# A change to a kernel

A Trainium2 kernel in raw Bass. Each change is traced through the code before it is run; then its result is given, and at the end why.

## The inputs

From the reference program:

~~~python
kernel_name = 'mk_recurrent_d1_jaxref_r4_b70172'
_drawn_inputs = setup_inputs
def setup_inputs(seed: int=0):
    np.random.seed(seed)
    _w = jnp.asarray
    def _L0_attn_setup():
        import jax, jax.numpy as jnp
        import numpy as np
        NUM_HEADS = 16
        key = jax.random.key(seed)
        ks = jax.random.split(key, 11)
        B, S, D = (4, 256, 256)
        M = 128
        hd = D // NUM_HEADS
        s = 0.02
        return {'x': jax.random.normal(ks[0], (B, S, D), jnp.float32), 'Wq': jax.random.normal(ks[1], (D, D), jnp.float32) * s, 'bq': jax.random.normal(ks[2], (D,), jnp.float32) * s, 'Wk': jax.random.normal(ks[3], (D, D), jnp.float32) * s, 'bk': jax.random.normal(ks[4], (D,), jnp.float32) * s, 'Wv': jax.random.normal(ks[5], (D, D), jnp.float32) * s, 'bv': jax.random.normal(ks[6], (D,), jnp.float32) * s, 'Wo': jax.random.normal(ks[7], (D, D), jnp.float32) * s, 'bo': jax.random.normal(ks[8], (D,), jnp.float32) * s, 'rel_k': jax.random.normal(ks[9], (2 * M + 1, hd), jnp.float32), 'rel_v': jax.random.normal(ks[10], (2 * M + 1, hd), jnp.float32)}
    _L0_attn_in = _L0_attn_setup()
    def _L0_ffn_setup():
        import jax, jax.numpy as jnp
        import numpy as np
        D = 256
        H = 1024
        E = 8
        B, N = (2, 512)
        key = jax.random.key(seed)
        ks = jax.random.split(key, 5)
        x = jax.random.normal(ks[0], (B, N, D), dtype=jnp.float32)
        W1 = jax.random.normal(ks[1], (E, D, H), dtype=jnp.float32) / np.sqrt(D)
        W2 = jax.random.normal(ks[2], (E, H, D), dtype=jnp.float32) / np.sqrt(H)
        Wg = jax.random.normal(ks[3], (D, E), dtype=jnp.float32) / np.sqrt(D)
        bg = jax.random.normal(ks[4], (E,), dtype=jnp.float32) * 0.01
        return {'x': x, 'W1': W1, 'W2': W2, 'Wg': Wg, 'bg': bg}
    _L0_ffn_in = _L0_ffn_setup()
    _d = {'L0_attn_x': _L0_attn_in['x'], 'L0_attn_Wq': _L0_attn_in['Wq'], 'L0_attn_bq': _L0_attn_in['bq'], 'L0_attn_Wk': _L0_attn_in['Wk'], 'L0_attn_bk': _L0_attn_in['bk'], 'L0_attn_Wv': _L0_attn_in['Wv'], 'L0_attn_bv': _L0_attn_in['bv'], 'L0_attn_Wo': _L0_attn_in['Wo'], 'L0_attn_bo': _L0_attn_in['bo'], 'L0_attn_rel_k': _L0_attn_in['rel_k'], 'L0_attn_rel_v': _L0_attn_in['rel_v'], 'L0_ffn_W1': _L0_ffn_in['W1'], 'L0_ffn_W2': _L0_ffn_in['W2'], 'L0_ffn_Wg': _L0_ffn_in['Wg'], 'L0_ffn_bg': _L0_ffn_in['bg']}
    _x0 = _d['L0_attn_x']
    _d['L0_attn_x'] = jax.random.normal(jax.random.fold_in(jax.random.key(seed), 1), (2, 2048, 256), dtype=_x0.dtype)
    del _x0
    return _d
def setup_inputs(seed=0):
    import zlib
    import numpy as np
    out = dict(_drawn_inputs(seed))
    spreads = {}
    factors = {'L0_attn_Wq': 4.998,
     'L0_attn_bq': 8.0,
     'L0_attn_Wk': 8.0,
     'L0_attn_bk': 64.0,
     'L0_attn_Wv': 8.0,
     'L0_attn_bv': 25.07,
     'L0_attn_bo': 7.984,
     'L0_attn_rel_k': 4.4,
     'L0_ffn_bg': 7.518}
    for name, (base, spread) in spreads.items():
        noise = np.random.default_rng([zlib.crc32(name.encode()), seed]).standard_normal(out[name].shape)
        drawn = base * np.exp(spread * noise) if base else spread * noise
        out[name] = jnp.asarray(drawn.astype(out[name].dtype))
    for name, factor in factors.items():
        out[name] = (out[name] * factor).astype(out[name].dtype)
    return out
~~~

## The kernel

This version passes the check below. Parts that the changes do not touch are left out, as marked.

~~~python
from contextlib import ExitStack
import concourse.bass as bass
from concourse import mybir
F32 = mybir.dt.float32
BF16 = mybir.dt.bfloat16
I32 = mybir.dt.int32
ALU = mybir.AluOpType
ACT = mybir.ActivationFunctionType
AX_X = mybir.AxisListType.X
P = 128
B, S, D = 2, 2048, 256
HEADS, HD = 16, 16
NBH = HEADS * B
NB = S // P
TILES = B * S // P
DC = D // P
M = 128
NE, FF = 8, 1024
FC = FF // P
XT = TILES + NE - 1
RING = 3
# ... lines 22 to 35 left out
CH = 4
CW = S // CH
LAG_R = 14
LAG_T = 18
# ... lines 40 to 50 left out
def wait(eng, sem, value):
    if not (isinstance(value, int) and value <= 0):
        eng.wait_ge(sem, value)
def chain(eng, sem):
    count = [0]
# ... lines 56 to 60 left out
def project(nc, io, dram, con, lg_all, pos_i, expert_i):
# ... lines 62 to 69 left out
    with ExitStack() as ctx:
        def sb(name, shape, dt):
            return ctx.enter_context(nc.sbuf_tensor(name, shape, dt))
        def sem(name):
            return ctx.enter_context(nc.semaphore(name))
# ... lines 75 to 93 left out
        tp = [ctx.enter_context(nc.psum_tensor(f"tp{i}", [P, 512], F32)) for i in range(2)]
        pq = [ctx.enter_context(nc.psum_tensor(f"pq{i}", [P, 512], F32)) for i in range(2)]
        pv = [ctx.enter_context(nc.psum_tensor(f"pv{i}", [P, 512], F32)) for i in range(2)]
# ... lines 97 to 100 left out
        before = sb("before", [P, P], BF16)
# ... lines 102 to 159 left out
        with nc.Block() as block:
            @block.sync
            def _(sp):
# ... lines 163 to 180 left out
                for slot in range(len(KTERM)):
                    sp.dma_start(con["rel_k"][slot * HD:(slot + 1) * HD, :], rk_terms[:, KTERM[slot], :]).then_inc(rk_out, 16)
# ... lines 183 to 196 left out
            def _(pool):
# ... lines 198 to 200 left out
                for m in (con["ident"], con["ident_bf"]):
                    pool.affine_select(out=m[:, :], in_=m[:, :], compare_op=ALU.not_equal, fill=1.0, base=0,
                                       pattern=[[-1, P]], channel_multiplier=1).then_inc(ident_set, 1)
                pool.iota(iota_i[:, :], pattern=[[1, XT]], base=0, channel_multiplier=0).then_inc(iota_set, 1)
# ... lines 205 to 207 left out
                pool.affine_select(out=before[:, :], in_=before[:, :], compare_op=ALU.is_gt, fill=0.0, base=0,
                                   pattern=[[1, P]], channel_multiplier=-1).then_inc(tri_set, 1)
                v_pairs = dram["v"].rearrange("(h b) p i d -> b p h (i d)", b=B)
                for b in range(B):
# ... lines 212 to 215 left out
                    pool.wait_ge(vg_evac, NB * (b + 1))
                    pool.dma_start(v_pairs[b], v_all[:, :, NB * b:NB * (b + 1), :].rearrange("p h t d -> p h (t d)")).then_inc(v_out, 16)
                pool.wait_ge(v_out, 16 * B)
            @block.vector
            def _(dve):
                v = nc.vector
                def relative_keys():
# ... lines 223 to 229 left out
                    v.tensor_tensor(rk_terms[:, 2, :], rkT[:, :], rk_terms[:, 1, :], ALU.subtract).then_inc(rk_split, 1)
                link = chain(dve, norm_link)
                def variance(tiles):
# ... lines 233 to 243 left out
                    v.tensor_tensor(vr, vr, tm, ALU.add).then_inc(var_ready, 1)
                def inverse(part, tiles):
# ... lines 246 to 250 left out
                    link(v.tensor_scalar(tm, tm, -0.5, 1.5, ALU.mult, ALU.add))
                    link(v.tensor_tensor(rs, rs, tm, ALU.mult))
                def normalise(c, half, out_count):
                    wait(dve, tr_mm, c * CT - CT)
                    wait(dve, xn_out[half], out_count)
                    for k in range(CT):
                        t = c * CT + k
                        v.tensor_scalar(xn[half][:, k, :], x_all[:, bass.ds(t, 1), :].rearrange("p t d -> p (t d)"), mean[:, bass.ds(t, 1)],
                                        rstd[:, bass.ds(t, 1)], ALU.subtract, ALU.mult).then_inc(xn_ready, 1)
                def first_rests(c, half):
                    for u in range(4):
                        dve.wait_ge(qk_evac, c * 4 + u + 1)
                        v.tensor_tensor(qf[half][u][:, :], qf[half][u][:, :], terms[half][u][:, 0, :], ALU.subtract).then_inc(rest_ready, 1)
                def third_terms(c, half):
                    for u in range(4):
                        dve.wait_ge(second_ready, c * 4 + u + 1)
                        v.tensor_tensor(terms[half][u][:, 2, :], qf[half][u][:, :], terms[half][u][:, 1, :], ALU.subtract).then_inc(split_done, 1)
                def values(c):
                    for k in range(CT):
                        t = c * CT + k
                        dve.wait_ge(vg_mm, t + 1)
                        v.tensor_tensor(v_all[:, :, bass.ds(t, 1), :].rearrange("p h t d -> p h (t d)"),
                                        pv[k % 2][:, 0:D].rearrange("p (h d) -> p h d", h=HEADS),
                                        bvg[:, 0:D].rearrange("p (h d) -> p h d", h=HEADS), ALU.add)
                        v.tensor_tensor(lg_all[:, bass.ds(t, 1), :].rearrange("p t e -> p (t e)"), pv[k % 2][:, D:D + NE],
                                        bvg[:, D:D + NE], ALU.add).then_inc(vg_evac, 1)
# ... lines 277 to 300 left out
                def over(ap, shape, axis):
                    return ap.unsqueeze(axis).to_broadcast(shape)
# ... lines 303 to 305 left out
                v.tensor_scalar(iota_e[:, :], iota_f[:, 0:NE], -float(NE), None, ALU.add)
                v.tensor_scalar(iota_c[:, :], iota_f[:, 0:TILES], float(P), None, ALU.mult)
                link(v.tensor_reduce(top[:, :], lg_all[:, :, :], AX_X, ALU.max))
                link(v.tensor_tensor(eq[:, :, :], lg_all[:, :, :], over(top[:, :], TE, 2), ALU.is_ge))
                link(v.tensor_tensor(eq[:, :, :], eq[:, :, :], over(iota_e[:, :], TE, 1), ALU.mult))
# ... lines 311 to 317 left out
                while k < TILES:
                    v.tensor_copy(cum[1 - a][:, 0:k, :], cum[a][:, 0:k, :])
                    link(v.tensor_tensor(cum[1 - a][:, k:, :], cum[a][:, k:, :], cum[a][:, 0:TILES - k, :], ALU.add))
# ... lines 321 to 323 left out
                link(v.tensor_reduce(nt[:, :], more[:, :, :], AX_X, ALU.add))
                link(v.tensor_copy(end[0][:, :], nt[:, :]))
                b, k = 0, 1
                while k < NE:
                    v.tensor_copy(end[1 - b][:, 0:k], end[b][:, 0:k])
                    link(v.tensor_tensor(end[1 - b][:, k:], end[b][:, k:], end[b][:, 0:NE - k], ALU.add))
                    b, k = 1 - b, 2 * k
                link(v.tensor_tensor(first[:, :], end[b][:, :], nt[:, :], ALU.subtract))
                link(v.tensor_scalar(first[:, :], first[:, :], float(P), None, ALU.mult))
                link(v.tensor_tensor(base[:, :, :], cum[a][:, :, :], tot[:, :, :], ALU.subtract))
                link(v.tensor_tensor(base[:, :, :], base[:, :, :], pr[:, 0, :].rearrange("p (t e) -> p t e", e=NE), ALU.add))
                link(v.tensor_tensor(base[:, :, :], base[:, :, :], over(first[:, :], TE, 1), ALU.add))
                link(v.tensor_tensor(base[:, :, :], base[:, :, :], oh[:, :, :], ALU.mult))
                link(v.tensor_reduce(posf[:, :], base[:, :, :], AX_X, ALU.add))
# ... lines 338 to 340 left out
                link(v.tensor_scalar(posf[:, :], posf[:, :], float(XT), None, ALU.mult))
                link(v.scalar_tensor_tensor(posf[:, :], rowf[:, :], 1.0 - P * XT, posf[:, :], ALU.mult, ALU.add))
# ... lines 343 to 345 left out
                link(v.tensor_reduce(expf[:, :], past[:, :, :], AX_X, ALU.add))
# ... lines 347 to 391 left out
            def _(pe):
                def turn(c, half):
                    for k in range(CT):
                        pe.wait_ge(xn_ready, c * CT + k + 1)
                        wait(pe, xT_evac, c * CT + k - 1)
                        for d in range(DC):
                            mm = nc.tensor.transpose(tp[k % 2][:, d * P:(d + 1) * P], xn[half][:, k, d * P:(d + 1) * P], con["ident"][:, :])
                        mm.then_inc(tr_mm, 1)
                def queries_keys(c, half):
                    pe.wait_ge(xT_evac, c * CT + CT)
                    for u in range(4):
                        w = wq if u < 2 else wk
                        wait(pe, qk_evac, c * 4 + u - 1)
                        for d in range(DC):
                            mm = nc.tensor.matmul(pq[u % 2][:, :], w[:, d, (u % 2) * P:(u % 2 + 1) * P], xT[half][:, d, :],
                                                  start=(d == 0), stop=(d == DC - 1))
                        mm.then_inc(qk_mm, 1)
                def values(c, half):
                    for k in range(CT):
                        wait(pe, vg_evac, c * CT + k - 1)
                        for d in range(DC):
                            mm = nc.tensor.matmul(pv[k % 2][:, 0:D + NE], xT[half][:, d, k * P:(k + 1) * P], wvg[:, d, :],
                                                  start=(d == 0), stop=(d == DC - 1))
                        mm.then_inc(vg_mm, 1)
# ... lines 416 to 436 left out
def attend(nc, io, dram, con, pos_i, slots_filled, wo, bo, attn):
    with ExitStack() as ctx:
        def sb(name, shape, dt):
            return ctx.enter_context(nc.sbuf_tensor(name, shape, dt))
        def sem(name):
            return ctx.enter_context(nc.semaphore(name))
        def two(name, shape, dt):
            return [sb(f"{name}{i}", shape, dt) for i in range(2)]
        q_front = two("q_front", [ROWS, S], BF16)
        k_front = two("k_front", [ROWS, S], BF16)
        q_back = two("q_back", [ALLROWS, S], BF16)
        k_left = two("k_left", [ALLROWS, S], BF16)
        k_right = two("k_right", [ALLROWS, S], BF16)
        rel = two("rel", [P, CH, WIN], F32)
# ... lines 451 to 463 stand in the diff
        negm = two("negm", [P, NB], F32)
        neg_scale = sb("neg_scale", [P, 1], F32)
        rel_ends = two("rel_ends", [P, NB, 3], F32)
        sh = sb("sh", [P, CH, 2], F32)
        shb = two("shb", [P, CH, 32], BF16)
        shT = sb("shT", [P, CH, 32], BF16)
        rden = sb("rden", [P, NB], F32)
        zero = sb("zero", [P, CH, 2], F32)
        empty = sb("empty", [P, XT, 2], I32)
        tok_i = sb("tok_i", [P, TILES, 2], I32)
        outT = pwin_T[:, 0, S - CW:S]
        v_raw = pwin_T[:, 1, S - CW:S - CW + NB * HD].rearrange("p (i d) -> p i d", d=HD)
# ... lines 476 to 478 left out
        prel = ctx.enter_context(nc.psum_tensor("prel", [P, 512], F32))
        pband = ctx.enter_context(nc.psum_tensor("pband", [P, 512], F32))
# ... lines 481 to 483 left out
        const_set = sem("const_set")
# ... lines 485 to 506 left out
        band_ready = sem("band_ready")
        prob_out = [sem(f"prob_out{r}") for r in range(4)]
        win_in = [sem(f"win_in{i}") for i in range(2)]
        st_mm = sem("st_mm")
        exp_done = sem("exp_done")
        pv_done = sem("pv_done")
        bandT_mm = sem("bandT_mm")
# ... lines 514 to 521 stand in the diff
        den_ready = sem("den_ready")
        norm_done = sem("norm_done")
        tok_set = sem("tok_set")
        slots_set = sem("slots_set")
        x_copied = sem("x_copied")
        wo_in = sem("wo_in")
        class Step:
            def __init__(self, hb, off):
                self.dn, self.s = divmod(off, NB)
                self.hb = hb
                self.par = self.dn % 2
                self.head = hb + self.dn // 2
                self.n = hb * 2 + self.dn
                self.r, self.g = divmod(self.s, CH)
                self.valid = not isinstance(hb, int) or 0 <= self.n < NBH
            def count(self, per, more):
                return self.sum(2 * per, self.dn * per + more)
            def count2(self, per, more):
                return self.sum(per, self.dn // 2 * per + more)
            def sum(self, per, more):
                return self.hb * per + more if more else (self.hb - 1) * per + per
# ... lines 543 to 546 left out
        def loop(step):
            for hb in range(HEADS):
                for off in range(-NB if at_start(hb) else 0, 2 * NB + (LAG_O if at_end(hb) else 0)):
                    step(hb, off)
        def pieces(j, g, gap_right, gap_left):
            blocks = range(CH * g, CH * g + CH)
            sel = dict(right=[i for i in blocks if i <= j - gap_right], left=[i for i in blocks if i >= j + gap_left])
            return [(kind, (at[0] - CH * g) * P, (at[-1] + 1 - CH * g) * P) for kind, at in sel.items() if at]
        def far_pieces(j, g):
            return pieces(j, g, 2, 2)
        def all_pieces(j, g):
            return pieces(j, g, 0, 1)
# ... lines 559 to 565 stand in the diff
                def step(hb, off):
                    if at_start(hb) and off == 1 - NB:
                        sp.dma_start(rv_ends[:, 0, :], io["rel_v"][0, :].partition_broadcast(P)).then_inc(const_in, 16)
                        sp.dma_start(rv_ends[:, 1, :], io["rel_v"][2 * M, :].partition_broadcast(P)).then_inc(const_in, 16)
                        sp.wait_ge(const_set, 1)
                        sp.dma_start(rv_win[:, 0, 0:HD], io["rel_v"][0:M, :]).then_inc(const_in, 16)
                        sp.dma_start(rv_win[:, 1, 0:HD], io["rel_v"][M:2 * M, :]).then_inc(const_in, 16)
                        sp.wait_ge(const_set, CONSTS + 3)
                    if off % NB == 0:
                        x = Step(hb, off + NB)
                        if x.valid:
                            wait(sp, s1_mm, x.count(64, -64))
                            load_stack(q_front[x.par], q_tab, 0, x, qf_in[x.par])
                            load_stack(k_front[x.par], k_tab, 1, x, kf_in[x.par])
                    if off % NB == 2:
                        x = Step(hb, off)
                        if x.valid:
                            wait(sp, st_mm, x.count(64, -64))
                            load_stack(q_back[x.par], q_tab, 0, x, back_in[x.par])
                            load_stack(k_left[x.par], k_tab, 1, x, back_in[x.par])
                            load_stack(k_right[x.par], k_tab, 1, x, back_in[x.par])
# ... lines 587 to 593 stand in the diff
                        sp.dma_start(dram["x_s"][off * P:(off + 1) * P, 0, :], x_tok[off * P:(off + 1) * P, :]).then_inc(x_copied, 16)
                    if hb == 2 and off == 2:
                        sp.dma_start(wo[:, :, :], io["woT"].rearrange("(c p) n -> p c n", p=P)).then_inc(wo_in, 16)
                        sp.dma_start(bo[:, :], io["bo"].partition_broadcast(P)).then_inc(wo_in, 16)
                    if off % CH != 1:
                        return
                    y = Step(hb, off - 9)
                    if y.valid:
                        sp.wait_ge(band_ready, y.count(16, 4 * y.r + 4))
                        wait(sp, win_in[y.r % 2], y.count(32, 16 * (y.r // 2 + 1) - 32))
                        sp.dma_start(dram["band_p"][y.par, 4 * y.r:4 * y.r + 4].rearrange("s p w -> p s w"),
                                     band[y.par][:, 4 * y.r:4 * y.r + 4, :]).then_inc(prob_out[y.r], 16)
                    x = Step(hb, off + LAG_R - 7)
                    r = x.r
                    if x.valid:
                        sp.wait_ge(rel_out[r], x.count(16, 16))
                        wait(sp, bandT_mm, x.count(16, min(4 * r + 5, NB) - 32))
                        wait(sp, prob_out[r], x.count(16, -16))
                        s0, s1 = 4 * r + (r == 0), 4 * r + 4 - (r == 3)
                        sp.dma_start(band[x.par][:, s0:s1, :], sheared(dram["rel"], x.par, s0, s1 - s0, WIN, WIN - 1, P, BAND)).then_inc(rel_in[x.par][r], 16)
                        if r == 0:
                            sp.dma_start(band[x.par][:, 0, P:BAND], sheared(dram["rel"], x.par, 0, 1, WIN, WIN - 1, 2 * P, BAND - P)[:, 0, :]).then_inc(rel_in[x.par][r], 16)
                        if r == 3:
                            sp.dma_start(band[x.par][:, NB - 1, 0:BAND - P], sheared(dram["rel"], x.par, NB - 1, 1, WIN, WIN - 1, P, BAND - P)[:, 0, :]).then_inc(rel_in[x.par][r], 16)
                    z = Step(hb, off - 13)
                    if z.valid:
                        sp.wait_ge(prob_out[z.r], z.count(16, 16))
                        wait(sp, winT_mm, z.count(16, 4 * z.r + 4 - 8))
                        sp.dma_start(pwin[z.r % 2][:, :, :], sheared(dram["band_p"], z.par, 4 * z.r, 4, BAND, BAND + 1, 0, NEARW)).then_inc(win_in[z.r % 2], 16)
                    x = Step(hb, off + LAG_R - 3)
                    r = x.r
                    if x.valid:
                        sp.wait_ge(sides_done, x.count(4, r + 1))
                        wait(sp, rel_in[x.par][r], x.count2(32 if r in (0, 3) else 16, 0))
                        sp.dma_start(dram["rel"][x.par, 4 * r:4 * r + 4].rearrange("s p w -> p s w"), rel[r % 2][:, :, :]).then_inc(rel_out[r], 16)
# ... lines 629 to 631 left out
                def load_stack(stack, t, of_keys, x, loaded):
                    row = 0
                    for n in RUNS:
                        first = (TERMS - n) * HD if of_keys else 0
                        sp.dma_start(stack[row:row + n * HD, :], t[x.head, first:first + n * HD, x.par * S:(x.par + 1) * S]).then_inc(loaded, 16)
                        row += n * HD
                def sheared(t, par, s, count, width, step_p, first, length):
                    return bass.AP(tensor=t.tensor, offset=t.offset + (par * NB + s) * P * width + first,
# ... lines 640 to 644 left out
            def _(pool):
                pool.memset(rv_win[:, :, :], 0.0).then_inc(const_set, 1)
                pool.memset(zero[:, :, :], 0.0).then_inc(const_set, 1)
                pool.memset(part[:, :, :, :], LOWEST).then_inc(const_set, 1)
                for p in range(2):
                    pool.memset(rel_ends[p][:, :, :], 0.0).then_inc(const_set, 1)
                    pool.memset(shb[p][:, :, :], 0.0).then_inc(const_set, 1)
                    pool.memset(rel[p][:, :, 0:1], 0.0).then_inc(const_set, 1)
                    pool.memset(band[p][:, 0, 0:P], 0.0).then_inc(const_set, 1)
                    pool.memset(band[p][:, NB - 1, BAND - P:BAND], 0.0).then_inc(const_set, 1)
                    for v in (v_far[0][p], v_far[1][p]):
# ... lines 656 to 682 stand in the diff
                            pool.wait_ge(v_built, q.count(1, 1))
                        if hb == 0:
                            pool.wait_ge(slots_set, 16)
                        rows = q_back[q.par][ROWS:ALLROWS, q.r * CW:(q.r + 1) * CW].rearrange("p (g b c) -> p b g c", g=CH, b=P // 32)
                        for b in range(P // 32):
                            if b > 0:
                                pool.wait_ge(rows_link, q.count(12, 3 * q.r + b))
# ... lines 690 to 702 stand in the diff
                        k = y.count(20, 5 * y.r)
                        four = slice(4 * y.r, 4 * y.r + 4)
                        t = shb[y.r % 2][:, :, 0:SHIFTS].rearrange("p g (k t) -> p g k t", k=2)
                        pool.wait_ge(rmax_ready, g + 1)
                        wait(pool, rows_tp, y.count(4, y.r - 1))
                        nc.gpsimd.tensor_tensor(sh[:, :, :], rel_ends[y.par][:, four, 0:2],
                                                rmax[y.par][:, four].unsqueeze(2).to_broadcast([P, CH, 2]), ALU.subtract).then_inc(shift_link, 1)
# ... lines 710 to 712 left out
                        nc.gpsimd.tensor_tensor(sh[:, :, :], sh[:, :, :], t[:, :, :, 0], ALU.subtract).then_inc(shift_link, 1)
# ... lines 714 to 716 left out
                        nc.gpsimd.tensor_tensor(sh[:, :, :], sh[:, :, :], t[:, :, :, 1], ALU.subtract).then_inc(shift_link, 1)
                        pool.wait_ge(shift_link, k + 5)
                        copied(t[:, :, :, 2], sh[:, :, :]).then_inc(shift_ready, 1)
                        wait(pool, band_ready, y.count(16, 4 * y.r + 4 - 32))
                        nc.gpsimd.tensor_tensor(negm[y.par][:, four], rmax[y.par][:, four], neg_scale[:, 0:1].to_broadcast([P, CH]),
                                                ALU.mult).then_inc(negm_ready, 1)
                    x = Step(hb, off + LAG_R - 3)
                    if off % CH == 1 and x.valid:
                        pool.wait_ge(r_evac, x.count(16, 4 * x.r + 4))
                        ends = rel[x.r % 2][:, :, M:M + RELS:RELS - 1]
                        copied(rel_ends[x.par][:, 4 * x.r:4 * x.r + 4, 0:2], ends).then_inc(ends_done, 1)
                        sides = rel[x.r % 2][:, :, :].rearrange("p g (b w) -> p g b w", w=M)[:, :, 0:4:3, 1:M]
                        nc.gpsimd.tensor_tensor(sides, ends.unsqueeze(3).to_broadcast([P, CH, 2, M - 1]), zero_sides, ALU.add).then_inc(sides_done, 1)
                    z = Step(hb, off)
                    if off % NB == 9 and z.valid:
                        pool.wait_ge(v_in, z.count(16, 16))
                        wait(pool, all_pv, z.count(1, -1))
                        for k in range(2):
                            ins = nc.gpsimd.tensor_tensor(v_far[k][z.par][:, :, 0:HD], v_raw,
                                                          rv_ends[:, k, :].unsqueeze(1).to_broadcast([P, NB, HD]), ALU.add)
                        ins.then_inc(v_built, 1)
                    if at_start(hb) and off == 0:
                        pool.iota(empty[:, :, 0].rearrange("p (a r) -> p a r", r=RING), pattern=[[0, XT // RING], [P, RING]], base=TILES * P,
                                  channel_multiplier=1).then_inc(tok_set, 1)
                        pool.iota(empty[:, :, 1], pattern=[[0, XT]], base=0, channel_multiplier=0).then_inc(tok_set, 1)
                        for k in range(2):
                            pool.iota(tok_i[:, :, k], pattern=[[P, TILES]], base=0, channel_multiplier=1).then_inc(tok_set, 1)
                        pool.wait_ge(tok_set, 4)
                        pool.dma_start(dram["slots"].rearrange("(p t) k -> p t k", p=P), empty[:, :, :]).then_inc(slots_set, 16)
                    first = 2 * NB + 3
# ... lines 747 to 755 left out
            def _(pe):
                def step(hb, off):
                    a = Step(hb, off)
                    t = Step(hb, off - LAG_T)
                    x = Step(hb, off + LAG_R)
                    w = Step(hb, off - LAG_T - 1)
                    o = Step(hb, off - LAG_O)
                    ended = Step(hb, off - LAG_T - 2)
                    def turn_back():
                        pe.wait_ge(out_evac, o.count(1, 1))
                        wait(pe, norm_done, o.count(1, 0))
                        wait(pe, r_evac, x.count(16, x.s + 1) if x.valid else NBH * 16)
                        for r in range(CH):
                            mm = nc.tensor.transpose(prel[:, r * P:(r + 1) * P], pwin_T[:, 0, S - CW + r * P:S - CW + (r + 1) * P], con["ident"][:, :])
# ... lines 770 to 779 stand in the diff
                        return mm
                    def turn_band():
                        bl = band_blocks(t.s)
                        pe.wait_ge(band_ready, t.count(16, bl[-1] + 1))
                        wait(pe, bandT_evac, t.count(16, t.s))
                        for i in bl:
                            b = t.s - i + 1
                            mm = nc.tensor.transpose(pband[:, (i - t.s + 1) * P:(i - t.s + 2) * P], band[t.par][:, i, b * P:(b + 1) * P], con["ident"][:, :])
                        mm.then_inc(bandT_mm, 1)
                    def key_values():
# ... lines 790 to 793 left out
                        pe.wait_ge(bandT_evac, w.count(16, w.s + 1))
                        values = dict(right=v_far[1][w.par], left=v_far[0][w.par])
                        for nth in range(2):
                            for g in range(CH):
                                ps = all_pieces(w.s, g)
                                if nth < len(ps):
                                    kind, c0, c1 = ps[nth]
                                    mm = weighted(g, c0, c1, values[kind][:, w.s, :], probs_T[w.s % 2][:, g * CW + c0:g * CW + c1],
                                                  first=(w.s == 0 and nth == 0))
                        mm.then_inc(pv_done, 1)
                    if t.valid and t.s == 0:
                        if at_start(hb) and t.n == 0:
                            pe.wait_ge(shift_set, 8)
                            pe.wait_ge(const_set, CONSTS + 3)
                        pe.wait_ge(back_in[t.par], t.count2(144, 144))
                        pe.wait_ge(rows_copied, t.count(4, 3))
                    for u in range(CH):
                        if a.valid:
                            if a.s == 0 and u == 0:
                                pe.wait_ge(qf_in[a.par], a.count2(48, 48))
                                pe.wait_ge(kf_in[a.par], a.count2(48, 48))
                            wait(pe, s1_used, a.count(64, 4 * a.s + u - 1))
                            nc.tensor.matmul(ps1[u % 2][:, :], q_front[a.par][:, a.s * P:(a.s + 1) * P], k_front[a.par][:, u * CW:(u + 1) * CW],
                                             start=True, stop=True).then_inc(s1_mm, 1)
                        if t.valid:
                            wait(pe, exp_done, t.count(64, 4 * t.s + u - 1))
                            if t.s == 0 and u == CH - 1:
                                pe.wait_ge(rows_copied, t.count(4, 4))
                            for kind, c0, c1 in far_pieces(t.s, u):
                                k = dict(right=k_right, left=k_left)[kind][t.par]
# ... lines 824 to 832 stand in the diff
                            wait(pe, r_evac, x.count(16, x.s))
                            if t.s == LAG_O - LAG_T:
                                wait(pe, norm_done, t.count(1, 0))
                            nc.tensor.matmul(prel[:, 0:RELS], q_front[x.par][:, x.s * P:(x.s + 1) * P], con["rel_k"][:, :], start=True, stop=True).then_inc(r_mm, 1)
                        if u == (2 if w.s == 0 else 1) and w.valid:
# ... lines 838 to 851 stand in the diff
                        mm.then_inc(winT_mm, 1)
                loop(step)
            @block.vector
            def _(dve):
                for p in range(2):
                    nc.vector.memset(k_left[p][ROWS:ALLROWS, :], 0.0).then_inc(shift_set, 1)
# ... lines 858 to 862 left out
                dve.wait_ge(const_set, CONSTS + 3)
                def step(hb, off):
                    a = Step(hb, off)
                    i = a.s
                    w = Step(hb, off - LAG_T - 1)
                    last = Step(hb, off - 1)
                    shifted = Step(hb, off - 5)
# ... lines 870 to 874 left out
                    def add_relative():
                        dve.wait_ge(max_link, links + 1)
                        dve.wait_ge(ends_done, last.count(4, last.r + 1))
                        nc.vector.tensor_tensor(lm[:, :, :], lm[:, :, :], rel_ends[last.par][:, four, :], ALU.add).then_inc(max_link, 1)
                    def row_maxima():
                        dve.wait_ge(max_link, links + 2)
                        wait(dve, negm_ready, last.count(4, last.r + 1 - 8))
                        nc.vector.tensor_reduce(rmax[last.par][:, four], lm[:, :, :], AX_X, ALU.max).then_inc(rmax_ready, 1)
                    maxima = (piece_maxima, add_relative, row_maxima)
                    def shift_rows():
                        dve.wait_ge(shift_ready, shifted.count(4, shifted.r + 1))
                        wait(dve, rows_copied, shifted.count(4, shifted.r))
                        nc.vector.transpose(shT[:, :, :].rearrange("p g k -> p (g k)"), shb[shifted.r % 2][:, :, :].rearrange("p g k -> p (g k)")).then_inc(rows_tp, 1)
# ... lines 888 to 894 stand in the diff
                                dve.wait_ge(v_built, w.count(1, 2))
                        nc.vector.tensor_copy(pwin_T[:, :, w.s * P:(w.s + 1) * P], pnear.rearrange("p (b c) -> p b c", b=2)).then_inc(winT_evac, 1)
                    for u in range(CH):
                        if a.valid and a.g == 0 and u == 0:
                            dve.wait_ge(rel_in[a.par][a.r], a.count2(32 if a.r in (0, 3) else 16, 32 if a.r in (0, 3) else 16))
                        if a.valid:
                            dve.wait_ge(s1_mm, a.count(64, 4 * a.s + u + 1))
                            blocks = range(CH * u, CH * u + CH)
                            parts = [(0, [j for j in blocks if j <= i - 2]), (1, [j for j in blocks if j >= i + 2]),
                                     (2, [j for j in blocks if abs(j - i) <= 1])]
                            for kind, sel in [(kind, sel) for kind, sel in parts if sel]:
                                src = ps1[u % 2][:, (sel[0] - CH * u) * P:(sel[-1] + 1 - CH * u) * P]
                                peak = part[:, a.s, kind, u:u + 1]
                                if kind == 2:
                                    b = sel[0] - i + 1
                                    dst = band[a.par][:, a.s, b * P:(b + len(sel)) * P]
                                    ins = nc.vector.tensor_tensor_reduce(dst, src, dst, 1.0, LOWEST, ALU.add, ALU.max, peak)
# ... lines 912 to 914 left out
                        if u == 0 and w.valid:
                            window()
                        if u == CH - 1 and off % CH == 1 and shifted.valid:
                            shift_rows()
                        if last.valid and last.g == CH - 1 and u < 3:
                            maxima[u]()
                    o = Step(hb, off - LAG_O)
                    if o.s == NB - 1 and o.valid:
                        back = prel[:, :].rearrange("p (r g d) -> p r g d", r=CH, g=CH)
                        rv = rden[:, :].rearrange("p (r g) -> p r g", r=CH)
                        dve.wait_ge(back_mm, o.count(1, 1))
                        nc.vector.reciprocal(rv, back[:, :, :, HD]).then_inc(den_ready, 1)
                        dve.wait_ge(den_ready, o.count(1, 1))
                        dst = attn[:, o.n, :, :].rearrange("p (g r) d -> p r g d", g=CH)
                        nc.vector.tensor_tensor(dst, back[:, :, :, 0:HD], rv.unsqueeze(3).to_broadcast([P, CH, CH, HD]), ALU.mult).then_inc(norm_done, 1)
                loop(step)
            @block.scalar
            def _(act):
                def step(hb, off):
                    ended = Step(hb, off - LAG_T - 2)
                    x = Step(hb, off + LAG_R)
                    t = Step(hb, off - LAG_T)
                    y = Step(hb, off - 5)
                    w = Step(hb, off - LAG_T - 1)
                    def finished():
                        act.wait_ge(all_pv, ended.count(1, 1))
                        nc.scalar.activation(outT, pout[:, :], ACT.Copy).then_inc(out_evac, 1)
                    def near_keys():
# ... lines 943 to 945 left out
                        nc.scalar.activation(probs_T[t.s % 2][:, c0:c1], pband[:, c0 - b0:c1 - b0], ACT.Copy).then_inc(bandT_evac, 1)
                    def relative():
                        act.wait_ge(r_mm, x.count(16, x.s + 1))
                        if x.g == 0:
                            before = Step(hb, off + LAG_R - 8)
                            wait(act, rel_out[before.r], before.count(16, 16) if before.valid else 0)
                            wait(act, ends_done, x.count(4, x.r - 1))
# ... lines 953 to 959 stand in the diff
                            for _, c0, c1 in far_pieces(t.s, u):
                                ins = nc.scalar.activation(probs_T[t.s % 2][:, u * CW + c0:u * CW + c1], pst[u % 2][:, c0:c1], ACT.Exp, scale=SCALE)
                            ins.then_inc(exp_done, 1)
                        if u == 0 and ended.s == NB - 1 and ended.valid:
                            finished()
                        if u == 1 and x.valid:
                            relative()
                        if u == 2 and t.valid:
                            near_keys()
                    if y.valid:
# ... lines 970 to 973 left out
                        nc.scalar.activation(band[y.par][:, y.s, c0:c1], band[y.par][:, y.s, c0:c1], ACT.Exp,
                                             bias=negm[y.par][:, y.s:y.s + 1], scale=SCALE).then_inc(band_ready, 1)
                loop(step)
def experts(nc, io, dram, con, attn, expert_i, slots_filled, slots, wo, bo, out):
    SG, SR = 2, 4
    with ExitStack() as ctx:
        def sb(name, shape, dt):
            return ctx.enter_context(nc.sbuf_tensor(name, shape, dt))
        def sem(name):
            return ctx.enter_context(nc.semaphore(name))
        def two(name, shape, dt):
            return [sb(f"{name}{i}", shape, dt) for i in range(2)]
# ... lines 986 to 989 left out
        at = two("at", [P, D], F32)
        aT = two("aT", [P, DC, P], F32)
        s_rows = [sb(f"s_rows{i}", [P, SG, D], F32) for i in range(SR)]
        xs = ring("xs", [P, D], F32)
        xsT = two("xsT", [P, DC, P], F32)
        hid = two("hid", [P, FF], F32)
        hT = two("hT", [P, FC, P], F32)
        gate = two("gate", [P, D], F32)
        xg = ring("xg", [P, 2, D], F32)
        px = ctx.enter_context(nc.psum_tensor("px", [P, 512], F32))
        ph = [ctx.enter_context(nc.psum_tensor(f"ph{i}", [P, 512], F32)) for i in range(2)]
        pt = [ctx.enter_context(nc.psum_tensor(f"pt{i}", [P, 512], F32)) for i in range(2)]
        py = ctx.enter_context(nc.psum_tensor("py", [P, 512], F32))
# ... lines 1003 to 1026 left out
        def token_tile(t):
            return attn[:, :, :, :].rearrange("p (h b) i d -> p h b i d", b=B)[:, :, t // NB, t % NB, :]
# ... lines 1029 to 1034 left out
        with nc.Block() as block:
# ... lines 1036 to 1078 left out
            def _(pe):
                def turn_attn(t, h):
                    pe.wait_ge(at_ready, t + 1)
                    wait(pe, a_evac, t - 1)
                    for d in range(DC):
                        mm = nc.tensor.transpose(pa[h][:, d * P:(d + 1) * P], at[h][:, d * P:(d + 1) * P], con["ident"][:, :])
                    mm.then_inc(a_tp, 1)
                def project_out(t, h):
                    pe.wait_ge(a_evac, t + 1)
                    wait(pe, s_ready, t - 1)
                    for d in range(DC):
                        mm = nc.tensor.matmul(po[h][:, 0:D], aT[h][:, d, :], wo[:, d, :], start=(d == 0), stop=(d == DC - 1))
                    mm.then_inc(o_mm, 1)
# ... lines 1092 to 1096 left out
                def turn_x(T):
                    pe.wait_ge(xs_in[T % RING], landed(T))
                    wait(pe, x_evac, T)
                    for d in range(DC):
                        mm = nc.tensor.transpose(px[:, d * P:(d + 1) * P], xs[T % RING][:, d * P:(d + 1) * P], con["ident"][:, :])
                    mm.then_inc(x_tp, 1)
                def hidden(T, e, half):
# ... lines 1104 to 1106 left out
                    for d in range(DC):
                        mm = nc.tensor.matmul(ph[half][:, :], xsT[T % 2][:, d, :], w1[:, e, d, half * 512:(half + 1) * 512],
                                              start=(d == 0), stop=(d == DC - 1))
                    mm.then_inc(h_mm, 1)
                def turn_hidden(T, half):
                    pe.wait_ge(gelu_done, T * 2 + (half + 1))
                    wait(pe, hT_evac, T * 2 + half - 1)
                    for k in range(4):
                        j = half * 4 + k
                        mm = nc.tensor.transpose(pt[half][:, k * P:(k + 1) * P], hid[T % 2][:, j * P:(j + 1) * P], con["ident"][:, :])
                    mm.then_inc(h_tp, 1)
                def output(T, e):
                    wait(pe, y_used, T)
                    for j in range(FC):
                        if j % 4 == 0:
                            pe.wait_ge(hT_evac, T * 2 + (j // 4 + 1))
                        mm = nc.tensor.matmul(py[:, 0:D], hT[T % 2][:, j, :], w2[:, e, j, :], start=(j == 0), stop=(j == FC - 1))
                    mm.then_inc(y_mm, 1)
# ... lines 1125 to 1167 left out
            def _(dve):
# ... lines 1169 to 1171 left out
                def add_bias(t, h):
# ... lines 1173 to 1176 left out
                    nc.vector.tensor_tensor(s_rows[g % SR][:, t % SG, :], po[h][:, 0:D], bo[:, :], ALU.add).then_inc(s_ready, 1)
# ... lines 1178 to 1194 left out
                def finish(T):
                    g, r = gate[T % 2], T % RING
                    dve.wait_ge(tanh_done, T + 1)
                    nc.vector.scalar_tensor_tensor(g[:, :], g[:, :], 1.0, py[:, 0:D], ALU.add, ALU.mult).then_inc(y_used, 1)
                    dve.wait_ge(y_used, T + 1)
                    dve.wait_ge(xg_in[r], landed(T))
                    nc.vector.scalar_tensor_tensor(g[:, :], g[:, :], 0.5, xg[r][:, 1, :], ALU.mult, ALU.mult).then_inc(gated, 1)
                    dve.wait_ge(gated, T + 1)
                    nc.vector.tensor_tensor(xg[r][:, 0, :], g[:, :], xg[r][:, 0, :], ALU.add).then_inc(res_ready, 1)
# ... lines 1204 to 1225 left out
        def sb(name, shape, dt):
            return ctx.enter_context(nc.sbuf_tensor(name, shape, dt))
# ... lines 1228 to 1264 left out
~~~

## The check

Each version is built for the chip and then run in the instruction-level simulator with its race detector on. The run must end, and the outputs must be finite and agree with the reference within bounds. A version can fail by a data race, a semaphore race, a deadlock, NaN or inf, wrong values, a read of memory that it has not written, or a refusal by the build. The simulator fills memory that was never written with NaN and refuses most reads of bytes that still belong to an earlier tile. The race detector takes semaphore waits and drains, with what follows from them, as order. Queue order serves between TensorE's matmuls and transposes, except in the row-tile case below; on another engine it does not order a compute instruction's write after an earlier compute instruction's read, whatever the distance. It also counts as data races, when nothing orders them, two engines on one PSUM bank and 32-partition quadrant, reads included; two matmuls from different row tiles of one tiling mode into one bank and quadrant; and two Pool instructions in which different Q7 cores both read or both write the same 16 partitions, the cores being counted from each operand's start partition. A wait on an engine's compute instruction covers its earlier compute instructions. Most reads of SBUF or PSUM bytes last written under another tensor's name are refused, padding included.

## Change 1, to the kernel above

~~~diff
--- before.py
+++ after.py
@@ -451,13 +451,13 @@
         band = two("band", [P, NB, BAND], F32)
         pwin = two("pwin", [P, CH, NEARW], F32)
         pwin_T = sb("pwin_T", [P, 2, S], F32)
-        left_T = sb("left_T", [P, NB, P], F32)
-        left_mask = sb("left_mask", [P, P], BF16)
+        left = sb("left", [P, CH, P], F32)
+        left_sum = two("left_sum", [P, CH], F32)
+        left_mask = sb("left_mask", [P, P], F32)
         probs_T = two("probs_T", [P, S], F32)
         v_far = [two(f"v_far{k}", [P, NB, 32], F32) for k in range(2)]
         rv_ends = sb("rv_ends", [P, 2, HD], F32)
         rv_win = sb("rv_win", [P, 2, 32], F32)
-        rv_left = sb("rv_left", [P, 32], F32)
         part = sb("part", [P, NB, 3, CH], F32)
         lm = sb("lm", [P, CH, 3], F32)
         rmax = two("rmax", [P, NB], F32)
@@ -514,8 +514,9 @@
         bandT_evac = sem("bandT_evac")
         winT_mm = sem("winT_mm")
         winT_evac = sem("winT_evac")
+        left_link = sem("left_link")
         left_ready = sem("left_ready")
-        near_pv = sem("near_pv")
+        left_set = sem("left_set")
         all_pv = sem("all_pv")
         out_evac = sem("out_evac")
         back_mm = sem("back_mm")
@@ -559,7 +560,7 @@
         def near_columns(j):
             bl = band_blocks(j)
             return bl[0] * P, (bl[-1] + 1) * P
-        CONSTS = 20
+        CONSTS = 19
         with nc.Block() as block:
             @block.sync
             def _(sp):
@@ -587,7 +588,7 @@
                     if off % NB == 4:
                         x = Step(hb, off)
                         if x.valid:
-                            wait(sp, near_pv, x.count(2, -2))
+                            wait(sp, all_pv, x.count(1, -1))
                             wait(sp, v_built, x.count(1, 0))
                             sp.dma_start(v_raw, v_tab[x.n]).then_inc(v_in, 16)
                     if hb == 1 and off < TILES:
@@ -656,27 +657,47 @@
                         pool.memset(v[:, :, HD:HD + 1], 1.0)
                         pool.memset(v[:, :, HD + 1:32], 0.0).then_inc(const_set, 1)
                 pool.memset(left_mask[:, :], 1.0).then_inc(const_set, 1)
-                pool.memset(rv_left[:, :], 0.0).then_inc(const_set, 1)
                 pool.memset(neg_scale[:, :], -SCALE).then_inc(const_set, 1)
                 pool.wait_ge(const_set, CONSTS)
                 pool.affine_select(out=left_mask[:, :], in_=left_mask[:, :], compare_op=ALU.is_gt, fill=0.0, base=0,
-                                   pattern=[[1, P]], channel_multiplier=-1).then_inc(const_set, 1)
+                                   pattern=[[-1, P]], channel_multiplier=1).then_inc(const_set, 1)
                 pool.wait_ge(const_in, 16 * 4)
-                nc.gpsimd.tensor_tensor(rv_left[:, 0:HD], rv_ends[:, 0, :], rv_ends[:, 1, :], ALU.subtract).then_inc(const_set, 1)
                 nc.gpsimd.tensor_tensor(rv_win[:, :, 0:HD], rv_win[:, :, 0:HD], rv_ends[:, :, :], ALU.subtract).then_inc(const_set, 1)
+                pool.wait_ge(const_set, CONSTS + 2)
+                nc.gpsimd.tensor_tensor(rv_win[0:1, 0, 0:HD], rv_ends[0:1, 0, :], rv_ends[0:1, 1, :], ALU.subtract).then_inc(const_set, 1)
                 pool.wait_ge(const_set, CONSTS + 3)
                 zero_sides = zero[:, :, :].unsqueeze(3).to_broadcast([P, CH, 2, M - 1])
                 def copied(dst, src):
                     return nc.gpsimd.tensor_tensor(dst, src, zero[:, :, :], ALU.add)
                 def step(hb, off):
+                    t = Step(hb, off - LAG_T)
+                    if t.g == 0 and t.valid:
+                        pool.wait_ge(win_in[t.r % 2], t.count(32, 16 * (t.r // 2 + 1)))
+                        nc.gpsimd.tensor_copy(pwin[t.r % 2][:, :, 0], left_sum[t.r % 2][:, :]).then_inc(left_set, 1)
+                    l = Step(hb, off - 6)
+                    if l.g == CH - 1 and l.valid:
+                        pool.wait_ge(band_ready, l.count(16, 4 * l.r + 4))
+                        wait(pool, left_set, l.count(4, l.r - 1))
+                        k = l.count(28, 7 * l.r)
+                        own = band[l.par][:, 4 * l.r:4 * l.r + 4, P:2 * P]
+                        nc.gpsimd.tensor_tensor(left[:, :, :], own, left_mask[:, :].unsqueeze(1).to_broadcast([P, CH, P]), ALU.mult).then_inc(left_link, 1)
+                        for h in range(6):
+                            n = P >> (h + 1)
+                            pool.wait_ge(left_link, k + h + 1)
+                            nc.gpsimd.tensor_tensor(left[:, :, 0:n], left[:, :, 0:n], left[:, :, n:2 * n], ALU.add).then_inc(left_link, 1)
+                        pool.wait_ge(left_link, k + 7)
+                        nc.gpsimd.tensor_tensor(left_sum[l.r % 2][:, :], left[:, :, 0], left[:, :, 1], ALU.add).then_inc(left_ready, 1)
                     q = Step(hb, off - 6)
                     if off % CH == 2 and q.valid:
                         pool.wait_ge(rows_tp, q.count(4, q.r + 1))
                         if q.r == 0:
                             wait(pool, st_mm, q.count(64, -64))
-                        left = Step(hb, off - LAG_T - 2)
-                        if left.valid:
-                            pool.wait_ge(left_ready, left.count(16, left.s + 1))
+                        window = Step(hb, off - LAG_T)
+                        if window.valid:
+                            pool.wait_ge(left_set, window.count(4, window.r + 1))
+                        sums = Step(hb, off - 8)
+                        if sums.valid:
+                            pool.wait_ge(left_ready, sums.count(4, sums.r + 1))
                         sides = Step(hb, off + LAG_R - 4)
                         pool.wait_ge(sides_done, sides.count(4, sides.r + 1) if sides.valid else NBH * 4)
                         if off % NB == 10:
@@ -690,13 +711,6 @@
                             ins = nc.gpsimd.tensor_copy(rows[:, b], shT[32 * b:32 * b + SHIFTS, :, :])
                             ins.then_inc(rows_link if b < P // 32 - 1 else rows_copied, 1)
                         pool.wait_ge(rows_copied, q.count(4, q.r + 1))
-                    w = Step(hb, off - LAG_T - 1)
-                    if w.valid:
-                        pool.wait_ge(bandT_evac, w.count(16, w.s + 1))
-                        if w.s == 0:
-                            wait(pool, all_pv, w.count(1, 0))
-                        own = probs_T[w.s % 2][:, w.s * P:(w.s + 1) * P]
-                        nc.gpsimd.tensor_tensor(left_T[:, w.s, :], own, left_mask[:, :], ALU.mult).then_inc(left_ready, 1)
                     y = Step(hb, off - 4)
                     if off % CH == 0 and y.valid:
                         g = y.count(4, y.r)
@@ -770,10 +784,6 @@
                         mm.then_inc(back_mm, 1)
                     def weighted(g, c0, c1, values, probs, first=False):
                         return nc.tensor.matmul(pout[32 * g:32 * g + 32, c0:c1], values, probs, start=first, stop=False, skip_group_check=True)
-                    def left_values():
-                        for g in range(CH):
-                            mm = weighted(g, 0, CW, rv_left[:, :], left_T[:, CH * g:CH * g + CH, :].rearrange("p i c -> p (i c)"))
-                        return mm
                     def near_values(b):
                         for g in range(CH):
                             mm = weighted(g, 0, CW, rv_win[:, b, :], pwin_T[:, b, g * CW:(g + 1) * CW])
@@ -824,9 +834,6 @@
                                 mm = nc.tensor.matmul(pst[u % 2][:, c0:c1], k[:, t.s * P:(t.s + 1) * P], q_back[t.par][:, u * CW + c0:u * CW + c1],
                                                       start=True, stop=True)
                             mm.then_inc(st_mm, 1)
-                        if u == 0 and ended.s == NB - 1 and ended.valid:
-                            pe.wait_ge(left_ready, ended.count(16, 16))
-                            left_values().then_inc(all_pv, 1)
                         if u == 0 and x.valid:
                             if x.s == 0:
                                 pe.wait_ge(qf_in[x.par], x.count2(48, 48))
@@ -838,14 +845,15 @@
                             key_values()
                         if u == 2 and t.valid:
                             turn_band()
-                        if u >= 2 and w.s == NB - 1 and w.valid:
+                        if u == CH - 1 and w.s == NB - 1 and w.valid:
                             pe.wait_ge(winT_evac, w.count(16, 16))
-                            near_values(u - 2).then_inc(near_pv, 1)
+                            near_values(0)
+                            near_values(1).then_inc(all_pv, 1)
                         if u == 2 and o.s == NB - 1 and o.valid:
                             turn_back()
                     if t.valid:
                         if t.g == 0:
-                            pe.wait_ge(win_in[t.r % 2], t.count(32, 16 * (t.r // 2 + 1)))
+                            pe.wait_ge(left_set, t.count(4, t.r + 1))
                         wait(pe, winT_evac, t.count(16, t.s))
                         for b in range(2):
                             mm = nc.tensor.transpose(pnear[:, b * P:(b + 1) * P], pwin[t.r % 2][:, t.g, b * P:(b + 1) * P], con["ident"][:, :])
@@ -888,7 +896,7 @@
                     def window():
                         dve.wait_ge(winT_mm, w.count(16, w.s + 1))
                         if w.s == 0:
-                            wait(dve, near_pv, w.count(2, 0))
+                            wait(dve, all_pv, w.count(1, 0))
                         if w.s == NB - CH:
                             wait(dve, back_mm, w.count(1, 0))
                             if Step(hb, off - LAG_T - 1 + NB).valid:
@@ -953,7 +961,6 @@
                         nc.scalar.activation(rel[x.r % 2][:, x.g, M:M + RELS], prel[:, 0:RELS], ACT.Copy).then_inc(r_evac, 1)
                     if t.valid:
                         wait(act, pv_done, t.count(16, t.s - 1))
-                        wait(act, left_ready, t.count(16, t.s - 1))
                     for u in range(CH):
                         if t.valid:
                             act.wait_ge(st_mm, t.count(64, 4 * t.s + u + 1))
~~~

### Trace

1. The hunks in order.
- Buffers: `left_T` and `rv_left` go. `left` [P,CH,P] and `left_sum` (two of [P,CH]) come, and `left_mask` becomes F32.
- Semaphores: `near_pv` goes, `left_link` and `left_set` come, and `left_ready` changes meaning.
- `CONSTS` goes from 20 to 19.
- SP: the `v_raw` load waits on `all_pv` instead of `near_pv`.
- Pool setup: the `rv_left` memset goes, the mask pattern flips, and row 0 of `rv_win` is rewritten.
- Pool step: a `t` block writes `pwin[..][:, :, 0]` and increments `left_set`. An `l` block builds `left_sum`. The guards before the row copies change, and the `left_T` block goes.
- PE: `left_values` goes. `near_values(0)` and `near_values(1)` are issued together, with `all_pv` on the last. The transposes into `pnear` wait on `left_set`.
- DVE: `window` waits on `all_pv`.
- ACT: the `left_ready` wait goes.

2. Space. `left_T` took 16*128*4 = 8192 bytes per partition, while `left` takes 4*128*4 = 2048 and `left_sum` 32. The F32 mask adds 256. Usage falls.

3. Constants. Is 19 right? `rv_win`, `zero` and `part` give 3. Each `p` gives `rel_ends`, `shb`, `rel`, two `band` and two `v_far`, which is 7, so 14 in all. `left_mask` and `neg_scale` give 2. The sum is 19. The `affine_select`, the full `rv_win` subtraction and the row 0 subtraction raise it to 22 = `CONSTS + 3`, which is what SP, PE and DVE wait for. SP's earlier wait of `CONSTS + 3` stands after its four `const_in` loads, so it does not block them.

4. Arithmetic. Window column w of query row p is band column p + w, so it holds relative position w - 128. Column 0 stands for -128, where `rel_v[0] - rv_ends[0]` is zero. That column is therefore free to carry another sum. In its own block a key uses the right value, so each key below the query needs left minus right. The new row `rv_win[0:1, 0, 0:HD]` is exactly that difference. The mask in query-row form keeps p - column > 0, which the flipped pattern gives. The values are right if the order holds.

5. The `rv_win` row write. It overwrites what the full subtraction wrote, and `pool.wait_ge(const_set, CONSTS + 2)` separates the two. Both start at partition 0, so the Q7 core is the same.

6. The tree. `n` runs 64, 32, 16, 8, 4, 2. The multiplication brings `left_link` to k+1, and pass h waits for k+h+1 and raises it to k+h+2. The last pass reaches k+7, which the final add waits for. The stride per head and batch is 4*7 = 28, agreeing with `l.count(28, 7 * l.r)`. Does the next batch's multiplication overwrite `left` while the final add still reads it? That add is issued at an offset of 4r+9. At 4r+10, `sums` has s = 4r+2, so `pool.wait_ge(left_ready, sums.count(4, sums.r + 1))` waits for it before the next batch.

7. The Q7 guards before the row copies. At offset 10, `sums` covers the offset 9 batch and `sides` covers the copy block of offset 9. From offset 18, `window` covers the same step's `left_set` copy. The copies themselves are closed by `rows_copied`.

8. The two-slot `left_sum`. Batch r is written when `off - 6 = 4r + 3`, that is at offset 4r+9. It is read in the `t` block when `off - LAG_T = 4r`; with `LAG_T = 18` that is offset 4r+18. Batch r+2 takes the same slot at offset 4r+17, which is one step before the read. What does the guard do there?

9. First trips of `wait(pool, left_set, l.count(4, l.r - 1))`, with hb = 0 and n = 0:
- Offset 9, r = 0: `count(4, -1)` is -1, so `wait` skips it.
- Offset 13, r = 1: `more` is 0, and `sum` gives (0-1)*8+8 = 0, so it is skipped.
- Offset 17, r = 2: `count(4, 1)` = 0*8 + 1 = 1, a real wait for `left_set >= 1`.

10. Who increments `left_set`? Only the Pool copy under `if t.g == 0 and t.valid`. At offset 17, `Step(0, -1)` has dn = -1 and n = -1, so it is not valid, and no earlier offset gives a valid `t`. The first increment is issued at offset 18, in the following step of the same Pool program. Pool waits at offset 17 for an increment that stands later in its own instruction stream. `semaphore left_set` is new, and no other printed or changed line raises it, so the wait can never be met.

11. Can the `t` block at offset 18 be issued ahead? In raw Bass the block is emitted in loop order and a `wait_ge` holds the sequencer. The Trainium skill's PSUM page gives this queue as strict FIFO, without reordering. Nothing gets past the wait.

12. Would the offset 17 wait be reached at all? At offset 9 Pool needs `band_ready >= 4`. ACT raises it in the steps with `off - 5` = 0 to 3, after `negm_ready` from Pool's offset 4. At offset 17 it needs 12, from ACT's offset 16, where `negm` comes from Pool's offset 12. PE and ACT do not need `left_set` before t.s = 0, at offset 18. So Pool arrives there.

13. Other places, briefly. In a middle trip, n = 1 and r = 0, the guard's value is 4-1 = 3, so batch 2 of n = 0 must be copied. That copy comes at offset 26, while the new batch comes at offset 16+9 = 25: the same inversion. The last batch, n = 31 and r = 3, has the same one-step inversion. On the PE side, `all_pv` now follows both `near_values`, so the `pwin_T` and `v_raw` reuse waits are at least as late as before. The `pwin` refill waits on `winT_mm`, which follows PE's `left_set` wait, so that overwrite is ordered.

14. Weighing. The arithmetic, the constants and the link counts hold, and no race was found in the steps before offset 17. The Pool self-wait at hb = 0, offset 17 is certain on every schedule. Once Pool stops, PE waits at offset 18 on `left_set`, and the rest follow. The forecast is a deadlock.

Verdict before the run: it deadlocks (chance of passing: 2 in 100).

### Result

The version deadlocked.

~~~text
DeadlockException: Deadlock detected!
simulate(): machine quiescent with 54 timeline(s) still parked — deadlock:
  core 0 I-11520: parked on SemWait { wait: SyncWait { sync_type: semaphore, id: 172, ant_name: Some("rows_copied"), wait_mode: sem_ge_imm, wait_value: Some(4), wait_reg: None }, receive_overhead_ns: 29 }
  core 0 I-2401: parked on SemWait { wait: SyncWait { sync_type: semaphore, id: 152, ant_name: Some("sides_done"), wait_mode: sem_ge_imm, wait_value: Some(8), wait_reg: None }, receive_overhead_ns: 0 }
  core 0 I-29141: parked on SemWait { wait: SyncWait { sync_type: semaphore, id: 147, ant_name: Some("s1_mm"), wait_mode: sem_ge_imm, wait_value: Some(77), wait_reg: None }, receive_overhead_ns: 7 }
[cut]
~~~

## Trying a fix

Steps 9 and 10 found it. With Pool held at offset 17 on `left_set`, SP lacks `sides_done` 8, PE lacks `rows_copied` 4 and DVE lacks `s1_mm` 77. Pool's line is not in the cut message. Four `left_sum` slots remove the inversions, including step 13's.

~~~diff
--- before.py
+++ after.py
@@ -453,5 +453,5 @@
         pwin_T = sb("pwin_T", [P, 2, S], F32)
         left = sb("left", [P, CH, P], F32)
-        left_sum = two("left_sum", [P, CH], F32)
+        left_sum = [sb(f"left_sum{i}", [P, CH], F32) for i in range(4)]
         left_mask = sb("left_mask", [P, P], F32)
         probs_T = two("probs_T", [P, S], F32)
@@ -674,9 +674,9 @@
                     if t.g == 0 and t.valid:
                         pool.wait_ge(win_in[t.r % 2], t.count(32, 16 * (t.r // 2 + 1)))
-                        nc.gpsimd.tensor_copy(pwin[t.r % 2][:, :, 0], left_sum[t.r % 2][:, :]).then_inc(left_set, 1)
+                        nc.gpsimd.tensor_copy(pwin[t.r % 2][:, :, 0], left_sum[t.r][:, :]).then_inc(left_set, 1)
                     l = Step(hb, off - 6)
                     if l.g == CH - 1 and l.valid:
                         pool.wait_ge(band_ready, l.count(16, 4 * l.r + 4))
-                        wait(pool, left_set, l.count(4, l.r - 1))
+                        wait(pool, left_set, l.count(4, l.r - 3))
                         k = l.count(28, 7 * l.r)
                         own = band[l.par][:, 4 * l.r:4 * l.r + 4, P:2 * P]
@@ -687,5 +687,5 @@
                             nc.gpsimd.tensor_tensor(left[:, :, 0:n], left[:, :, 0:n], left[:, :, n:2 * n], ALU.add).then_inc(left_link, 1)
                         pool.wait_ge(left_link, k + 7)
-                        nc.gpsimd.tensor_tensor(left_sum[l.r % 2][:, :], left[:, :, 0], left[:, :, 1], ALU.add).then_inc(left_ready, 1)
+                        nc.gpsimd.tensor_tensor(left_sum[l.r][:, :], left[:, :, 0], left[:, :, 1], ALU.add).then_inc(left_ready, 1)
                     q = Step(hb, off - 6)
                     if off % CH == 2 and q.valid:
~~~

Batch r of the next head and batch writes its slot at offset 4r+25, and the copy it must follow stands at 4r+18, so the guard is satisfiable and still orders write after read. The two extra slots hold 32 bytes, less than `left_T` freed. The last sum has no direct `left_ready` wait; it reaches its copy through `left_set`, `winT_mm` and `win_in`. The main risk is a race that the early stop hid beyond offset 17. Chance of passing: 82 in 100.

The patched version passed the check.

The run confirms that the guard can now be met and that the deadlock is gone, with no race found behind it; the patched version was not run on a chip. The patch cures the fault: a writer still waits for the slot's last reader, now one four batches back. It gives up only two more slots, which hold 32 bytes per partition. The slots, indices and guard were tested together, none alone.

## Why change 1 failed

A `wait_ge` holds the rest of its engine's stream, so a wait can never be met when the only increment that could satisfy it stands later in that same stream. The rule comes from the code; a chip would hang too. Before the change the Pool reuse wait for `left_T` was on `all_pv`, which PE raised after its last read, so it did not depend on a later Pool instruction.

The trace in hindsight. The forecast was right, by the right cause; steps 8 to 10 decided it.

Step 14, "PE waits at offset 18 on `left_set`", is false. That wait stands after the u loop, and PE stops inside the loop at u = 3 on `rows_copied` >= 4.

The values recount: 19 constants, 28 links per head and batch, 3 against offsets 25 and 26. `sides_done` stopping short of 8 shows that Pool halted before its sides block of offset 17. DVE at offset 19 is past its `shift_ready` >= 4 wait of offset 17, which Pool meets at offset 16, so Pool had come at least that far.

The patched version also bears out the trace where it found the arithmetic, the constants and the link counts sound: none of them was changed, and the check passed.

To carry over. When a new slot-reuse guard waits on a semaphore raised by the same engine, write down the loop step of the wait and of the increment that satisfies it; if that engine issues the reader of a slot after the slot's next writer, the slots are too few for that order and the guard can never be met.
